# A change to a kernel

A Trainium2 kernel in raw Bass. Each change is traced through the code before it is run; then its result is given, and at the end why.

## The inputs

From the reference program:

~~~python
kernel_name = 'mk_vit_tower_cls_d1_tok_img256_r4_5b6f8b'
~~~

The reference program's inputs, by name, type and shape:

~~~text
x: float32 [64, 1, 112, 112]
cls_tok: float32 [1, 1, 64]
L0_tok_W: float32 [7, 64]
L0_tok_b: float32 [64]
L0_attn_qkv_w: float32 [192, 64]
L0_attn_qkv_b: float32 [192]
L0_attn_proj_w: float32 [64, 64]
L0_attn_proj_b: float32 [64]
L0_attn_logit_scale: float32 [8]
L0_attn_mlp1_w: float32 [96, 2]
L0_attn_mlp1_b: float32 [96]
L0_attn_mlp2_w: float32 [8, 96]
L0_attn_mlp2_b: float32 [8]
L0_ffn_Wq_pk: float32 [64, 512]
L0_ffn_pk_keys: float32 [2, 64, 8, 32]
L0_ffn_Wq: float32 [64, 512]
L0_ffn_keys_table: float32 [32768, 64]
L0_ffn_values_table: float32 [32768, 64]
L0_ffn_Wo: float32 [512, 64]
~~~

## The kernel

This version passes the check below. Parts that the changes do not touch are left out, as marked.

~~~python
from contextlib import ExitStack
import numpy as np
import concourse.bass as bass
from concourse import mybir
F32 = mybir.dt.float32
F32R = mybir.dt.float32r
ALU = mybir.AluOpType
ACT = mybir.ActivationFunctionType
AX = mybir.AxisListType
B, IMG, C = 64, 112, 64
GRID = 8
L = GRID * GRID + 1
H, HD = 8, 8
META = 96
NK, DK, TOPK = 64, 32, 16
NB = 8
T = NB * L
ITERS = B // NB
HALF = T // 2
TT, NT = T // 5, 5
CH = NK * NK // 128
UNITS = 2 * CH
SLOTS = UNITS // 2
RING = 6
R0 = 4
R1 = 3
NCAND = R0 * TOPK + (TOPK - R0) * R1
LOWEST = -3.0e38
MASKED = -1.0e30
EXP_CAP = 80.0
ROUNDING = 2.0 ** -20
EPS = 1e-5
SCALE2 = float(C) ** -0.5
ROWS = 24
MAPS, TOK, LN1, QK, VAL, NRM, ATT = ROWS + 2, ROWS + 4, ROWS + 6, ROWS + 16, ROWS + 20, ROWS + 22, ROWS + 30
TASKS, PERIOD = 2 * NB, 6
PROJ = ATT + TASKS * PERIOD + 11
LN2 = PROJ + 4
def shape_constants():
    def resize(n):
        scale = n / GRID
        x = (np.arange(GRID) + 0.5) * scale - 0.5
        w = np.maximum(0.0, 1.0 - np.abs(x[:, None] - np.arange(n)[None, :]) / scale)
        return w / w.sum(axis=1, keepdims=True)
    def haar(n):
        lo, hi = np.zeros((n // 2, n)), np.zeros((n // 2, n))
        i = np.arange(n // 2)
        lo[i, 2 * i] = lo[i, 2 * i + 1] = hi[i, 2 * i] = 0.7071067811865476
        hi[i, 2 * i + 1] = -0.7071067811865476
        return lo, hi
# ... lines 51 to 71 left out
def build(nc, d):
    with ExitStack() as ctx:
        def sb(name, shape, dt=F32):
            return ctx.enter_context(nc.sbuf_tensor(name, shape, dt))
        pass_sems = []
        def bsem(name):
            s = ctx.enter_context(nc.semaphore(name))
            pass_sems.append(s)
            return s
        image_in = bsem("image_in")
# ... lines 82 to 92 left out
        kx_ready, s_mm, s_add, s_red, s_sub, s_exp, s_sum, s_inv = (
            bsem("kx_ready"), bsem("s_mm"), bsem("s_add"), bsem("s_red"), bsem("s_sub"), bsem("s_exp"),
            bsem("s_sum"), bsem("s_inv"))
        pt_mm, pt_out, o_mm, o_out, ot_mm, ot_out, proj_mm, h2_ready = (
            bsem("pt_mm"), bsem("pt_out"), bsem("o_mm"), bsem("o_out"), bsem("ot_mm"), bsem("ot_out"),
            bsem("proj_mm"), bsem("h2_ready"))
        front_sems = [s for s in pass_sems if s is not ln_ready]
        sc_mm, sc_out, shift_ready, z_ready, rz_ready, st_mm, hi_ready, st_ready = (
            bsem("sc_mm"), bsem("sc_out"), bsem("shift_ready"), bsem("z_ready"), bsem("rz_ready"),
            bsem("st_mm"), bsem("hi_ready"), bsem("st_ready"))
# ... lines 103 to 112 left out
        attend_sems = pass_sems[pass_sems.index(s2_mm):]
        y_mm, y_out, y_stored = bsem("y_mm"), bsem("y_out"), bsem("y_stored")
        h_moved = bsem("h_moved")
        def sem(name):
            return ctx.enter_context(nc.semaphore(name))
# ... lines 118 to 124 left out
        ident = sb("ident", [128, 128])
# ... lines 126 to 156 left out
        stat = sb("stat", [TT, 4, 4])
# ... lines 158 to 160 left out
        xf, hf = hx[0:C, :], hx[C:128, :]
        qk = sb("qk", [128, T])
# ... lines 163 to 167 left out
        inv = scratch_v[0:L, 0:NB * 128].rearrange("p (b c) -> p b c", b=NB)
        expo, pt = scratch[0:L, 0:2, :], scratch[0:L, 2:4, :]
        hid, rel, mlp1 = (wts[0:META + 1, 0, 0:2 * L - 1], wts[0:3, 1, 0:2 * L - 1],
                          wts[0:3, 2, 0:META])
        kx_t = sb("kx", [128, 2, HALF])
        kx = kx_t[0:C, :, :].rearrange("p a (h m) -> p a h m", h=H // 2)
        rows, maps = kx_t[0:IMG, 0, 0:NB * 32], kx_t[:, 1, 0:NB * GRID]
        nrm_t = sb("nrm", [L, 2 * C])
        nrm, o_tok = (nrm_t[:, :].rearrange("p (b h) -> p b h", b=NB),
                      nrm_t[:, :].rearrange("p (a c) -> p a c", a=2))
        std = sb("std", [L, NB])
        red = sb("red", [L, 2, 2, H // 2])
        ps = ctx.enter_context(nc.psum_tensor("ps", [128, 8, 512], F32))
        NA, FR, ACC, TK, AT = 3, 3, 4, 5, 6
        def pair(parts):
            return ps[0:parts, AT:AT + 2, 0:HALF]
        def halves(ap):
            return ap.rearrange("p (s t) -> p s t", s=2)
        def half(ap, s):
            return ap[:, s * HALF:(s + 1) * HALF]
        x_v = d["x"].rearrange("b c y x -> y (b c) x")
# ... lines 189 to 196 left out
        def tile_at(u, step):
            t = (u - step) // 4
            return t if (u - step) % 4 == 0 and 0 <= t < NT else None
        def task_at(q, step):
            j = (q - ATT - step) // PERIOD
            return j if (q - ATT - step) % PERIOD == 0 and 0 <= j < TASKS else None
        def slots(kind):
            for hh in range(H + (kind == "last")):
                for u in range(SLOTS):
                    ahead = hh < H and (hh == H - 1 if kind == "first" else kind == "middle" or hh < H - 1)
                    yield (hh, u, hh * SLOTS + u, kind != "first" and hh < H, kind != "last", ahead,
                           kind != "first")
        def first_tile(kind, hh):
            return 0 if kind == "first" else NT * hh
        block = ctx.enter_context(nc.Block())
        @block.sync
        def _(sp):
            sp.dma_start(image, x_v[:, 0:NB, :]).then_inc(image_in, 16)
            for tile, name in consts:
                sp.dma_start(tile, d[name]).then_inc(consts_in, 16)
            sp.dma_start(spread_f, d["spread"]).then_inc(spread_in, 16)
            for h in range(H - 2):
                sp.dma_start(table[:, h, :, :].rearrange("p c n -> p (c n)"), d["table"][:, h, :])\
                  .then_inc(tables_in[h], 16)
            sp.wait_ge(consts_in, 16 * len(consts))
            sp.wait_ge(spread_in, 16)
            sp.wait_ge(set_mm, 2)
            sp.wait_ge(set_dve, 2)
            for h in range(H - 2, H):
                sp.dma_start(table[:, h, :, :].rearrange("p c n -> p (c n)"), d["table"][:, h, :])\
                  .then_inc(tables_in[h], 16)
            sp.wait_ge(image_in, 16)
            sp.drain().then_inc(pass_end, 1)
            sp.wait_ge(pass_clear, 1)
            with sp.Fori(0, ITERS - 1) as it:
                sp.dma_start(image, x_v[:, bass.ds(it * NB + NB, NB), :]).then_inc(image_in, 16)
                sp.wait_ge(y_out, 1)
                sp.dma_start(out_v[bass.ds(it, 1), :, :, :].rearrange("i p t c -> (i p) t c"),
                             y_sb.rearrange("p (t c) -> p t c", t=NT)).then_inc(y_stored, 16)
                sp.wait_ge(y_stored, 16)
                sp.drain().then_inc(pass_end, 1)
                sp.wait_ge(pass_clear, it + 2)
                sp.nop(nofuse=True)
            for k, block_id in enumerate([ITERS - 1, 0]):
                sp.wait_ge(y_out, k + 1)
                sp.dma_start(out_v[block_id, :, :, :], y_sb.rearrange("p (t c) -> p t c", t=NT))\
                    .then_inc(y_stored, 16)
                sp.wait_ge(y_stored, 16 * (k + 1))
        @block.gpsimd
        def _(pool):
            P = nc.gpsimd
            P.memset(eps[:, :], EPS).then_inc(set_pool, 1)
            P.memset(mean[:, :], 1.0 / C).then_inc(set_pool, 1)
            P.memset(kv[:, :], 0.0).then_inc(set_pool, 1)
            P.memset(q2[:, :], 0.0).then_inc(set_pool, 1)
            P.memset(h_sb[:, :], 0.0).then_inc(set_pool, 1)
            pool.wait_ge(set_pool, 5)
            pool.wait_ge(consts_in, 16 * len(consts))
            def front(q):
                for s in range(2):
                    if q == NRM + 3 + s:
                        pool.wait_ge(nrm_inv, 1)
                        P.tensor_copy(inv[:, 4 * s:4 * s + 4, :].rearrange("p b (h d) -> p b h d", d=HD),
                                      nrm[:, 4 * s:4 * s + 4, :].unsqueeze(3).to_broadcast([L, 4, 2 * H, HD]))\
                            .then_inc(nrm_spread, 1)
                j = task_at(q, -2)
                if j is not None:
                    b, s = j // 2, j % 2
                    pool.wait_ge(qk_unit, 4)
                    if j >= 2:
                        pool.wait_ge(s_mm, j - 1)
                    P.tensor_tensor(kx[:, j % 2, :, :],
                                    xf[:, b * L:(b + 1) * L].unsqueeze(1).to_broadcast([C, H // 2, L]),
                                    head_of[0:C, 4 * s:4 * s + 4].unsqueeze(2)
                                    .to_broadcast([C, H // 2, L]), ALU.mult).then_inc(kx_ready, 1)
                j = task_at(q, 3)
                if j is not None:
                    pool.wait_ge(s_red, j + 1)
                    e = expo[:, j % 2, :].rearrange("p (h m) -> p h m", h=H // 2)
                    P.tensor_tensor(e, e, red[:, j % 2, 0, :].unsqueeze(2).to_broadcast([L, H // 2, L]),
                                    ALU.subtract).then_inc(s_sub, 1)
            def candidates(n):
                pool.wait_ge(best_ready, 6 * (n + 1))
                if n >= 1:
                    pool.wait_ge(top_ready, 5 * (n - 1) + 2)
                b0, b1 = best[:, n % 2, 0, :], best[:, n % 2, 1, :]
                P.tensor_tensor(cand[:, 0:R0 * TOPK].rearrange("p (a b) -> p a b", a=R0),
                                b0[:, 0:R0].unsqueeze(2).to_broadcast([TT, R0, TOPK]),
                                b1.unsqueeze(1).to_broadcast([TT, R0, TOPK]), ALU.add)
                P.tensor_tensor(cand[:, R0 * TOPK:NCAND].rearrange("p (a b) -> p a b", b=R1),
                                b0[:, R0:TOPK].unsqueeze(2).to_broadcast([TT, TOPK - R0, R1]),
                                b1[:, 0:R1].unsqueeze(1).to_broadcast([TT, TOPK - R0, R1]), ALU.add)\
                    .then_inc(cand_ready, 1)
# ... lines 290 to 304 left out
            def attend(hh, u):
                s = s2[0:L, :].rearrange("p (b m) -> p b m", b=NB)
                if u == 5:
                    pool.wait_ge(s2_red, hh + 1)
                    P.tensor_tensor(s, s, red2[:, 0, :].unsqueeze(2).to_broadcast([L, NB, L]), ALU.subtract)\
                        .then_inc(s2_sub, 1)
                if u == 10:
                    pool.wait_ge(s2_inv, hh + 1)
                    P.tensor_tensor(s, s, red2[:, 1, :].unsqueeze(2).to_broadcast([L, NB, L]), ALU.mult)\
                        .then_inc(p2_ready, 1)
            def run(kind):
                for hh, u, q, dense, front_on, ahead, behind in slots(kind):
                    n0 = first_tile(kind, hh)
                    if ahead and tile_at(u, 4) is not None:
                        candidates(n0 + tile_at(u, 4))
                    if ahead and tile_at(u, 10) is not None:
                        threshold(n0 + tile_at(u, 10))
                    if behind:
                        attend(hh, u)
                    if front_on:
                        front(q)
                    if kind == "middle" and hh == H - 1 and u == 0:
                        pool.wait_ge(ln_ready, 4)
                        for s in front_sems:
                            pool.sem_clear(s)
                    if kind == "middle" and hh == H - 1 and u == 30:
                        pool.wait_ge(q2_out, H)
                        for s in attend_sems:
                            pool.sem_clear(s)
            def clear(kind):
                early = front_sems + attend_sems if kind == "middle" else []
                for s in pass_sems:
                    if s not in early:
                        pool.sem_clear(s)
                pool.nop().then_inc(pass_clear, 1)
            run("first")
            pool.wait_ge(pass_end, 4)
            pool.nop(nofuse=True)
            clear("first")
            with pool.Fori(0, ITERS - 1) as it:
                run("middle")
                pool.wait_ge(pass_end, it * 4 + 8)
                pool.nop(nofuse=True)
                clear("middle")
            run("last")
        @block.tensor
        def _(pe):
            mm = nc.tensor.matmul
            tr = nc.tensor.transpose
            pe.wait_ge(consts_in, 16 * len(consts))
            mm(ps[0:META, 0, 0:2 * L - 1], mlp1, rel, start=True, stop=True).then_inc(set_mm, 1)
            for g in range(2 * H):
                last = mm(ps[0:C, 2 + g // 8, (g % 8) * NK:(g % 8 + 1) * NK], pk_q[:, g, :], pk_k[:, g, :],
# ... lines 358 to 367 left out
            def layernorm(q, n, start):
                for s in range(2):
                    if q == start + 2 * s:
                        if s == 1:
                            pe.wait_ge(cen_out, 2 * n + 1)
                        elif n == 0:
                            pe.wait_ge(h1_ready, 1)
                            pe.wait_ge(cls_set, 1)
                        else:
                            pe.wait_ge(h2_ready, 2)
                        mm(ps[0:C, FR, 0:HALF], center, half(hf, s), start=True, stop=True).then_inc(cen_mm, 1)
                    if q == start + 6 + 2 * s:
                        if s == 0:
                            pe.wait_ge(inv_ready, n + 1)
                        else:
                            pe.wait_ge(ln_ready, 2 * n + 1)
                        for b in range(4):
                            last = mm(ps[0:C, FR, b * L:(b + 1) * L],
                                      std[:, 4 * s + b:4 * s + b + 1].to_broadcast([L, C]), ident[0:L, 0:L],
                                      start=True, stop=True)
                        last.then_inc(inv_mm, 1)
                if q == start + 4:
                    pe.wait_ge(sq_ready, 2 * n + 2)
                    pe.wait_ge(cen_out, 2 * n + 2)
                    for b in range(NB):
                        last = mm(ps[0:L, FR, b:b + 1], sq[0:C, b * L:(b + 1) * L], mean[:, :],
                                  start=True, stop=True)
                    last.then_inc(var_mm, 1)
            def front(q):
                if q == ROWS:
                    pe.wait_ge(image_in, 16)
                    for b in range(NB):
                        last = mm(ps[0:IMG, FR, b * 32:(b + 1) * 32], image[:, b, :], filters[:, :],
                                  start=True, stop=True)
                    last.then_inc(rows_mm, 1)
# ... lines 403 to 415 left out
                for s in range(2):
                    if q == QK + 2 * s:
                        pe.wait_ge(ln_ready, 2)
                        if s == 1:
                            pe.wait_ge(qk_out, 1)
                        mm(ps[0:128, FR, 0:HALF], w_qk[:, :], half(xf, s), start=True, stop=True).then_inc(qk_mm, 1)
                if q == VAL:
                    pe.wait_ge(qk_out, 2)
# ... lines 424 to 434 left out
                for s in range(2):
                    if q == NRM + 4 + 2 * s:
                        pe.wait_ge(nrm_spread, s + 1)
                        if s == 1:
                            pe.wait_ge(qk_unit, 2)
                        for b in range(4):
                            last = mm(ps[0:128, FR, b * L:(b + 1) * L],
                                      inv[:, 4 * s + b, :],
                                      ident[0:L, 0:L], start=True, stop=True)
                        last.then_inc(nrm_turned, 1)
                j = task_at(q, 0)
                if j is not None:
                    b = j // 2
                    pe.wait_ge(kx_ready, j + 1)
                    if j == 1:
                        pe.wait_ge(s_add, 1)
                    if j >= 2:
                        pe.wait_ge(o_out, j - 1)
                    mm(ps[0:L, FR, 0:HALF], qk[0:C, b * L:(b + 1) * L], kx[:, j % 2, :, :]
                       .rearrange("p h m -> p (h m)"), start=True, stop=True).then_inc(s_mm, 1)
                j = task_at(q, 8)
                if j is not None:
                    pe.wait_ge(s_exp, j + 1)
                    if j < TASKS - 1:
                        pe.wait_ge(s_add, j + 2)
                    else:
                        pe.wait_ge(o_out, TASKS - 1)
                    for h in range(4):
                        last = tr(ps[0:L, FR, h * L:(h + 1) * L], expo[:, j % 2, h * L:(h + 1) * L],
                                  ident[0:L, 0:L])
                    last.then_inc(pt_mm, 1)
                j = task_at(q, 15)
                if j is not None and j % 2 == 1:
                    pe.wait_ge(o_out, j + 1)
                    pe.wait_ge(pt_out, min(j + 2, TASKS))
                    tr(ps[0:C, FR, 0:L], o_tok[:, (j // 2) % 2, :], ident[0:L, 0:L]).then_inc(ot_mm, 1)
                j = task_at(q, 10)
                if j is not None:
                    b, s = j // 2, j % 2
                    pe.wait_ge(pt_out, j + 1)
                    if j >= 2:
                        pe.wait_ge(ot_out, j // 2 if s == 0 else (j - 1) // 2)
                    for h in range(4):
                        last = mm(ps[0:L, FR, h * HD:(h + 1) * HD], pt[:, j % 2, h * L:(h + 1) * L],
                                  vf[:, b, (4 * s + h) * HD:(4 * s + h + 1) * HD], start=True, stop=True)
                    last.then_inc(o_mm, 1)
                for s in range(2):
                    if q == PROJ + 2 * s:
                        pe.wait_ge(ot_out, NB)
                        if s == 1:
                            pe.wait_ge(h2_ready, 1)
                        mm(ps[C:128, FR, 0:HALF], w_proj[:, :], half(xf, s), start=True, stop=True)\
                            .then_inc(proj_mm, 1)
                layernorm(q, 1, LN2)
            def scores(n, h, t):
                if n >= 1:
                    pe.wait_ge(sc_out, n)
                if n % NT >= 4 or n >= NT:
                    pe.wait_ge(st_ready, n - n % NT + max(0, n % NT - 3))
                if h == H:
                    pe.wait_ge(ln_ready, 4)
                src = xf if h == H else xh
                mm(ps[0:TT, TK, 0:128], src[:, t * TT:(t + 1) * TT], w_sim[:, h % H, :],
                   start=True, stop=True).then_inc(sc_mm, 1)
            def turn_scores(n):
                pe.wait_ge(sc_shifted, n + 1)
                pe.wait_ge(rz_ready, n + 1)
                pe.wait_ge(sc_out, n - n % NT + min(n % NT + 4, NT))
                if n >= 1:
                    pe.wait_ge(st_ready, n)
                tr(ps[0:128, TK, 128:128 + TT], sc[:, n % 4, :], ident[0:TT, 0:TT])
                mm(ps[0:128, TK, 256:256 + TT], stat[:, n % 4, 3:4].to_broadcast([TT, 128]), ident[0:TT, 0:TT],
                   start=True, stop=True).then_inc(st_mm, 1)
            def spread_scores(g):
                h, w = g // UNITS, g % UNITS
                s, c = w // CH, w % CH
                if w == 0 and h > 0:
                    pe.wait_ge(st_ready, NT * h)
                if g >= NA:
                    pe.wait_ge(w_ready, g - NA + 1)
                k = spread[:, c * 128:(c + 1) * 128]
                o = ps[0:128, g % NA, 0:HALF]
                mm(o, k, half(st_hi[:, h % 2, :], s), start=True, stop=False)
                mm(o, k, half(st_lo[:, h % 2, :], s), start=False, stop=True).then_inc(a_ready, 1)
            def add_rows(g):
                h, c = g // UNITS, g % CH
                pe.wait_ge(w_ready, g + 1)
                if g % UNITS == 0:
                    pe.wait_ge(tables_in[h], 16)
                if c == 0 and g > 0:
                    pe.wait_ge(kv_ready, g // CH)
                mm(ps[0:128, ACC, 0:HALF], table[:, h, c, :], wts[:, g % RING, :],
                   start=(c == 0), stop=(c == CH - 1)).then_inc(out_done, 1)
            def attend(hh, u):
                if u == 2:
                    if hh > 0:
                        pe.wait_ge(q2_out, hh)
                        pe.wait_ge(kv_ready, 2 * hh)
                    for b in range(NB):
                        last = mm(ps[0:L, AT + b // 4, (b % 4) * L:(b % 4 + 1) * L], q2[:, b * L:(b + 1) * L],
                                  kv[0:C, b * L:(b + 1) * L], start=True, stop=True)
                    last.then_inc(s2_mm, 1)
                if u == 12:
                    pe.wait_ge(p2_ready, hh + 1)
                    for b in range(NB):
                        last = tr(ps[0:L, AT + b // 4, (b % 4) * L:(b % 4 + 1) * L],
                                  s2[0:L, b * L:(b + 1) * L], ident[0:L, 0:L])
                    last.then_inc(pt2_mm, 1)
                if u == 14:
                    pe.wait_ge(pt2_out, hh + 1)
                    for b in range(NB):
                        last = tr(ps[0:L, AT, b * C:(b + 1) * C], kv[C:128, b * L:(b + 1) * L],
                                  ident[C:128, C:128])
                    last.then_inc(v2_mm, 1)
                if u == 16:
                    pe.wait_ge(v2_out, hh + 1)
                    for b in range(NB):
                        last = mm(ps[0:C, AT + b // 4, (b % 4) * L:(b % 4 + 1) * L], v2[:, b, :],
                                  pt2[:, b * L:(b + 1) * L], start=True, stop=True)
                    last.then_inc(o2_mm, 1)
                if u == 18:
                    pe.wait_ge(o2_out, hh + 1)
                    for s in range(2):
                        last = mm(ps[0:C, AT + s, 0:HALF], w_o2[:, (hh - 1) % H, :], half(o2, s),
                                  start=True, stop=True)
                    last.then_inc(ffn_mm, 1)
                if u == 20 and hh % H == 0:
                    pe.wait_ge(ffn_added, hh + 1)
                    for t in range(NT):
                        last = tr(ps[0:TT, AT, t * C:(t + 1) * C], h_sb[:, t * TT:(t + 1) * TT], ident[0:C, 0:C])
                    last.then_inc(y_mm, 1)
                if u == 28 and hh < H:
                    pe.wait_ge(ffn_added, hh + 1)
                    pe.wait_ge(y_out, 1)
                    for s in range(2):
                        last = mm(ps[0:C, AT + s, 0:HALF], w_q2[:, hh * C:(hh + 1) * C], half(xh, s),
                                  start=True, stop=True)
                    last.then_inc(q2_mm, 1)
            def run(kind):
                if kind != "first":
                    spread_scores(0)
                    spread_scores(1)
                for hh, u, q, dense, front_on, ahead, behind in slots(kind):
                    n0 = first_tile(kind, hh)
                    if dense:
                        spread_scores(2 * q + 2) if 2 * q + 2 < H * UNITS else None
                        add_rows(2 * q - 1) if q > 0 else None
                    if ahead and tile_at(u, 0) is not None:
                        scores(n0 + tile_at(u, 0), hh + 1, tile_at(u, 0))
                    if ahead and tile_at(u, 13) is not None:
                        turn_scores(n0 + tile_at(u, 13))
                    if behind:
                        attend(hh, u)
                    if front_on:
                        front(q)
                    if dense:
                        spread_scores(2 * q + 3) if 2 * q + 3 < H * UNITS else None
                        add_rows(2 * q)
                    if dense and q == H * SLOTS - 1:
                        add_rows(2 * q + 1)
            run("first")
# ... lines 596 to 603 left out
        def _(act):
            A = nc.scalar.activation
# ... lines 606 to 608 left out
            A(w_sim[:, :, :].rearrange("p h n -> p (h n)"),
              ps[0:C, 2:4, :].rearrange("p a n -> p (a n)"), ACT.Copy).then_inc(set_act, 1)
            act.wait_ge(set_mm, 3)
            A(pos_bias[:, :, 0:NK], ps[0:L, 4, :].rearrange("p (m h) -> p h m", h=H), ACT.Copy)\
# ... lines 613 to 618 left out
            def layernorm(q, n, start):
                for s in range(2):
                    if q == start + 2 * s:
                        act.wait_ge(cen_mm, 2 * n + s + 1)
                        A(half(sq[0:C, :], s), ps[0:C, FR, 0:HALF], ACT.Square).then_inc(sq_ready, 1)
                if q == start + 4:
                    act.wait_ge(var_mm, n + 1)
                    A(std[:, :], ps[0:L, FR, 0:NB], ACT.Sqrt, bias=eps[0:L, 0:1]).then_inc(std_ready, 1)
            def front(q):
                if q == ROWS:
                    act.wait_ge(rows_mm, 1)
                    A(rows, ps[0:IMG, FR, 0:NB * 32], ACT.Copy).then_inc(rows_out, 1)
                if q == MAPS:
                    act.wait_ge(maps_mm, 1)
                    A(maps, ps[0:128, FR, 0:NB * GRID], ACT.Copy).then_inc(maps_out, 1)
                if q == TOK:
                    act.wait_ge(tok_mm, 1)
                    act.wait_ge(cls_set, 1)
                if TOK <= q < TOK + 2:
                    h_tok = hf.rearrange("p (b n) -> p b n", b=NB)[:, :, 1:L]\
                        .rearrange("p b (i j) -> p j b i", j=GRID)
                    tok = ps[C:128, FR, :].rearrange("p (j b i) -> p j b i", j=GRID, b=NB)
                    for j in range(4 * (q - TOK), 4 * (q - TOK) + 4):
                        last = A(h_tok[:, j, :, :], tok[:, j, :, :], ACT.Identity, bias=tok_b)
                    if q == TOK + 1:
                        last.then_inc(h1_ready, 1)
                layernorm(q, 0, LN1)
                for s in range(2):
                    if q == QK + 2 * s:
                        act.wait_ge(qk_mm, s + 1)
                        A(half(qk[:, :], s), ps[0:128, FR, 0:HALF], ACT.Identity, bias=b_qk[:, 0:1])\
                            .then_inc(qk_out, 1)
                    if q == QK + 2 * s + 1:
                        act.wait_ge(qk_out, s + 1)
                        A(half(sq, s), half(qk[:, :], s), ACT.Square).then_inc(qk_sq, 1)
                if q == NRM:
                    act.wait_ge(nrm_mm, 1)
                    A(nrm.rearrange("p b h -> p (b h)"), ps[0:L, FR, 0:2 * C], ACT.Sqrt).then_inc(nrm_ready, 1)
                j = task_at(q, 4)
                if j is not None:
                    act.wait_ge(s_sub, j + 1)
                    A(expo[:, j % 2, :], expo[:, j % 2, :], ACT.Exp).then_inc(s_exp, 1)
                j = task_at(q, 8)
                if j is not None:
                    act.wait_ge(pt_mm, j + 1)
                    if j >= 2:
                        act.wait_ge(o_mm, j - 1)
                    A(pt[:, j % 2, :], ps[0:L, FR, 0:HALF], ACT.Copy).then_inc(pt_out, 1)
                j = task_at(q, 15)
                if j is not None and j % 2 == 1:
                    act.wait_ge(ot_mm, j // 2 + 1)
                    A(xf[:, (j // 2) * L:(j // 2 + 1) * L], ps[0:C, FR, 0:L], ACT.Copy).then_inc(ot_out, 1)
                layernorm(q, 1, LN2)
            def scores(n):
                act.wait_ge(sc_mm, n + 1)
                if n >= 4:
                    act.wait_ge(st_mm, n - 3)
                A(sc[:, n % 4, :], ps[0:TT, TK, 0:128], ACT.Copy).then_inc(sc_out, 1)
            def partition_sum(n):
                act.wait_ge(shift_ready, n + 1)
                A(cand_e[:, :], top[:, n % 4, 0:TOPK], ACT.Exp, bias=stat[:, n % 4, 1:2],
                  accum_out=stat[:, n % 4, 2:3]).then_inc(z_ready, 1)
            def turned_scores(n, h, t):
                act.wait_ge(st_mm, n + 1)
                if h >= 2 and t == 0:
                    act.wait_ge(kv_ready, 2 * h - 2)
                A(rz_row[:, h % 2, t * TT:(t + 1) * TT], ps[0:128, TK, 256:256 + TT], ACT.Copy)
                A(st_hi[:, h % 2, t * TT:(t + 1) * TT], ps[0:128, TK, 128:128 + TT], ACT.Copy)\
                    .then_inc(hi_ready, 1)
            def exp_unit(g):
                act.wait_ge(a_ready, g + 1)
                if g >= RING:
                    act.wait_ge(out_done, g - RING + 1)
                A(wts[:, g % RING, :], ps[0:128, g % NA, 0:HALF], ACT.Exp).then_inc(e_ready, 1)
            def attend(hh, u):
                if u == 7:
                    act.wait_ge(s2_sub, hh + 1)
                    A(s2[0:L, :], s2[0:L, :], ACT.Exp).then_inc(s2_exp, 1)
                if u == 12:
                    act.wait_ge(pt2_mm, hh + 1)
                    A(halves(pt2[:, :]), pair(L), ACT.Copy).then_inc(pt2_out, 1)
                if u == 14:
                    act.wait_ge(v2_mm, hh + 1)
                    A(v2.rearrange("p b c -> p (b c)"), ps[0:L, AT, :], ACT.Copy).then_inc(v2_out, 1)
                if u == 16:
                    act.wait_ge(o2_mm, hh + 1)
                    A(halves(o2[:, :]), pair(C), ACT.Copy).then_inc(o2_out, 1)
                if u == 20 and hh % H == 0:
                    act.wait_ge(y_mm, hh // H + 1)
                    A(y_sb, ps[0:TT, AT, 0:NT * C], ACT.Copy).then_inc(y_out, 1)
                if u == 28 and hh < H:
                    act.wait_ge(q2_mm, hh + 1)
                    A(halves(q2[:, :]), pair(C), ACT.Copy, scale=SCALE2).then_inc(q2_out, 1)
            def run(kind):
                for hh, u, q, dense, front_on, ahead, behind in slots(kind):
                    n0 = first_tile(kind, hh)
                    if dense:
                        exp_unit(2 * q)
                        exp_unit(2 * q + 1)
                    if ahead and tile_at(u, 0) is not None:
                        scores(n0 + tile_at(u, 0))
                    if ahead and tile_at(u, 11) is not None:
                        partition_sum(n0 + tile_at(u, 11))
                    if ahead and tile_at(u, 13) is not None:
                        turned_scores(n0 + tile_at(u, 13), 0 if kind == "first" else hh + 1, tile_at(u, 13))
                    if behind:
                        attend(hh, u)
                    if front_on:
                        front(q)
            run("first")
            act.drain().then_inc(pass_end, 1)
            act.wait_ge(pass_clear, 1)
            with act.Fori(0, ITERS - 1) as it:
                run("middle")
                act.drain().then_inc(pass_end, 1)
# ... lines 734 to 736 left out
        def _(dve):
            V = nc.vector
# ... lines 739 to 745 left out
            def layernorm(q, n, start):
                for s in range(2):
                    if q == start + 2 * s + 1:
                        dve.wait_ge(sq_ready, 2 * n + s + 1)
                        V.tensor_copy(half(xf, s), ps[0:C, FR, 0:HALF]).then_inc(cen_out, 1)
                    if q == start + 7 + 2 * s:
                        dve.wait_ge(inv_mm, 2 * n + s + 1)
                        V.tensor_tensor(half(xf, s), ps[0:C, FR, 0:HALF], half(xf, s), ALU.mult)\
                            .then_inc(ln_ready, 1)
                if q == start + 5:
                    dve.wait_ge(std_ready, n + 1)
                    V.reciprocal(std[:, :], std[:, :]).then_inc(inv_ready, 1)
            def front(q):
                if q == ROWS:
                    V.tensor_copy(hf.rearrange("p (b n) -> p b n", b=NB)[:, :, 0:1],
                                  cls_tok.unsqueeze(1).to_broadcast([C, NB, 1])).then_inc(cls_set, 1)
                layernorm(q, 0, LN1)
                if q == VAL + 1:
                    dve.wait_ge(v_mm, 1)
                    V.tensor_tensor(vf[:, :, :], ps[0:L, FR, :].rearrange("p (b c) -> p b c", b=NB),
                                    b_v[:, :].unsqueeze(1).to_broadcast([L, NB, C]), ALU.add).then_inc(v_out, 1)
                if q == NRM + 1:
                    dve.wait_ge(nrm_ready, 1)
# ... lines 769 to 779 left out
                            .then_inc(qk_unit, 1)
                j = task_at(q, 1)
                if j is not None:
                    dve.wait_ge(s_mm, j + 1)
                    if j >= 2:
                        dve.wait_ge(pt_mm, j - 1)
                    V.tensor_tensor(expo[:, j % 2, :], ps[0:L, FR, 0:HALF],
                                    pos_bias[:, 4 * (j % 2):4 * (j % 2) + 4, :].rearrange("p h m -> p (h m)"),
                                    ALU.add).then_inc(s_add, 1)
                j = task_at(q, 2)
                if j is not None:
                    dve.wait_ge(s_add, j + 1)
                    V.tensor_reduce(red[:, j % 2, 0, :], expo[:, j % 2, :].rearrange("p (h m) -> p h m", h=4),
                                    AX.X, ALU.max).then_inc(s_red, 1)
# ... lines 794 to 803 left out
                if j is not None:
                    b, s = j // 2, j % 2
                    dve.wait_ge(o_mm, j + 1)
                    dve.wait_ge(s_inv, j + 1)
                    if b >= 2:
                        dve.wait_ge(ot_mm, b - 1)
                    V.tensor_tensor(o_tok[:, b % 2, s * 32:s * 32 + 32].rearrange("p (h d) -> p h d", h=4),
                                    ps[0:L, FR, 0:32].rearrange("p (h d) -> p h d", h=4),
                                    red[:, j % 2, 1, :].unsqueeze(2).to_broadcast([L, 4, HD]), ALU.mult)\
                        .then_inc(o_out, 1)
                for s in range(2):
                    if q == PROJ + 2 * s + 1:
                        dve.wait_ge(proj_mm, s + 1)
                        V.scalar_tensor_tensor(out=half(hf, s), in0=ps[C:128, FR, 0:HALF], scalar=b_proj,
# ... lines 818 to 835 left out
            def top24(n, step):
                if step == 0:
                    dve.wait_ge(cand_ready, n + 1)
                    if n >= 4:
                        dve.wait_ge(st_mm, n - 3)
                    V.tensor_reduce(stat[:, n % 4, 0:1], best[:, n % 2, :, :].rearrange("p s k -> p (s k)"),
                                    AX.X, ALU.max, apply_absolute_value=True)
# ... lines 843 to 851 left out
            def invert_sum(n):
                dve.wait_ge(z_ready, n + 1)
                V.reciprocal(stat[:, n % 4, 3:4], stat[:, n % 4, 2:3]).then_inc(rz_ready, 1)
            def low_part(n, h, t):
                dve.wait_ge(hi_ready, n + 1)
                V.tensor_tensor(st_lo[:, h % 2, t * TT:(t + 1) * TT], ps[0:128, TK, 128:128 + TT],
                                st_hi[:, h % 2, t * TT:(t + 1) * TT].bitcast(F32), ALU.subtract)\
                    .then_inc(st_ready, 1)
            def mask_unit(g):
                dve.wait_ge(e_ready, g + 1)
                V.scalar_tensor_tensor(out=wts[:, g % RING, :], in0=ps[0:128, g % NA, 0:HALF], scalar=0.0,
                                       in1=wts[:, g % RING, :], op0=ALU.is_ge, op1=ALU.mult).then_inc(w_ready, 1)
            def take_sum(k):
                h, s = k // 2, k % 2
                dve.wait_ge(out_done, CH * (k + 1))
                if s == 0:
                    dve.wait_ge(v2_mm, h + 1)
                V.tensor_tensor(half(kv[:, :], s), ps[0:128, ACC, 0:HALF], half(rz_row[:, h % 2, :], s), ALU.mult)\
                    .then_inc(kv_ready, 1)
            def attend(hh, u):
                s = s2[0:L, :].rearrange("p (b m) -> p b m", b=NB)
                if u == 3:
                    dve.wait_ge(s2_mm, hh + 1)
                    if hh == 1:
                        dve.wait_ge(y_stored, 16)
                    for k in range(2):
                        last = V.tensor_tensor(
                            s[:, 4 * k:4 * k + 4, :], ps[0:L, AT + k, 0:HALF].rearrange("p (b m) -> p b m", b=4),
                            causal[:, :].unsqueeze(1).to_broadcast([L, 4, L]), ALU.add)
                    last.then_inc(s2_add, 1)
                if u == 4:
                    dve.wait_ge(s2_add, hh + 1)
                    V.tensor_reduce(red2[:, 0, :], s, AX.X, ALU.max).then_inc(s2_red, 1)
                if u == 8:
                    dve.wait_ge(s2_exp, hh + 1)
                    V.tensor_reduce(red2[:, 1, :], s, AX.X, ALU.add).then_inc(s2_sum, 1)
                if u == 9:
                    dve.wait_ge(s2_sum, hh + 1)
                    V.reciprocal(red2[:, 1, :], red2[:, 1, :]).then_inc(s2_inv, 1)
                if u == 19:
                    dve.wait_ge(ffn_mm, hh + 1)
                    if hh == 1:
                        dve.wait_ge(h_moved, 1)
                    V.tensor_tensor(halves(h_sb[:, :]), pair(C), halves(h_sb[:, :]), ALU.add)\
                        .then_inc(ffn_added, 1)
                if u == 21 and hh == 0:
                    dve.wait_ge(y_mm, 1)
                    V.tensor_copy(h_sb[:, :], hf).then_inc(h_moved, 1)
            def run(kind):
                for hh, u, q, dense, front_on, ahead, behind in slots(kind):
                    n0 = first_tile(kind, hh)
                    g = 2 * q
                    if dense:
                        mask_unit(g)
                    if behind and hh <= H and g > 0 and g % CH == 0 and g <= H * UNITS:
                        take_sum(g // CH - 1)
                    if dense:
                        mask_unit(g + 1)
                    if ahead:
                        h = 0 if kind == "first" else hh + 1
                        if tile_at(u, 14) is not None:
                            low_part(n0 + tile_at(u, 14), h, tile_at(u, 14))
                        if tile_at(u, 12) is not None:
                            invert_sum(n0 + tile_at(u, 12))
                        for step in reversed(range(5)):
                            if tile_at(u, 5 + step) is not None:
                                top24(n0 + tile_at(u, 5 + step), step)
                        for step in (1, 2, 3):
                            if tile_at(u, step) is not None:
                                best16(n0 + tile_at(u, step), step)
                    if behind:
                        attend(hh, u)
                    if front_on:
                        front(q)
                    if kind != "last" and hh == H - 1 and u == 30:
                        dve.wait_ge(ln_ready, 4)
                        if kind == "middle":
                            dve.wait_ge(q2_mm, H)
                        V.tensor_copy(xh[:, :], xf)
                if kind == "middle":
                    take_sum(2 * H - 1)
# ... lines 933 to 940 left out
def kernel(x, cls_tok, L0_tok_W, L0_tok_b, L0_attn_qkv_w, L0_attn_qkv_b, L0_attn_proj_w, L0_attn_proj_b,
# ... lines 942 to 972 left out
    for name, v in f.items():
        v = np.ascontiguousarray(v)
        arrays[f"in_{name}"] = v
        dram[name] = nc.dram_tensor(f"in_{name}", v.shape, mybir.dt.from_np(v.dtype), kind="ExternalInput").ap()
    dram["out"] = nc.dram_tensor("out", (B, L, C), F32, kind="ExternalOutput").ap()
# ... lines 978 to 981 left out
~~~

## The check

Each version is built for the chip and then run in the instruction-level simulator with its race detector on. The run must end, and the outputs must be finite and agree with the reference within bounds. A version can fail by a data race, a semaphore race, a deadlock, NaN or inf, wrong values, a read of memory that it has not written, or a refusal by the build. The simulator fills memory that was never written with NaN and refuses most reads of bytes that still belong to an earlier tile. The race detector takes semaphore waits and drains, with what follows from them, as order. Queue order serves between TensorE's matmuls and transposes, except in the row-tile case below; on another engine it does not order a compute instruction's write after an earlier compute instruction's read, whatever the distance. It also counts as data races, when nothing orders them, two engines on one PSUM bank and 32-partition quadrant, reads included; two matmuls from different row tiles of one tiling mode into one bank and quadrant; and two Pool instructions in which different Q7 cores both read or both write the same 16 partitions, the cores being counted from each operand's start partition. A wait on an engine's compute instruction covers its earlier compute instructions. Most reads of SBUF or PSUM bytes last written under another tensor's name are refused, padding included.

## Change 1, to the kernel above

~~~diff
--- before.py
+++ after.py
@@ -179,6 +179,8 @@
         red = sb("red", [L, 2, 2, H // 2])
         ps = ctx.enter_context(nc.psum_tensor("ps", [128, 8, 512], F32))
         NA, FR, ACC, TK, AT = 3, 3, 4, 5, 6
+        def bank(stage, kind):
+            return {"scores": 0, "weights": FR, "output": 1, "turned": 2}[stage] if kind == "first" else FR
         def pair(parts):
             return ps[0:parts, AT:AT + 2, 0:HALF]
         def halves(ap):
@@ -252,7 +254,7 @@
             P.memset(h_sb[:, :], 0.0).then_inc(set_pool, 1)
             pool.wait_ge(set_pool, 5)
             pool.wait_ge(consts_in, 16 * len(consts))
-            def front(q):
+            def front(q, kind):
                 for s in range(2):
                     if q == NRM + 3 + s:
                         pool.wait_ge(nrm_inv, 1)
@@ -322,8 +324,8 @@
                     if behind:
                         attend(hh, u)
                     if front_on:
-                        front(q)
-                    if kind == "middle" and hh == H - 1 and u == 0:
+                        front(q, kind)
+                    if kind != "last" and hh == H - 1 and u == 0:
                         pool.wait_ge(ln_ready, 4)
                         for s in front_sems:
                             pool.sem_clear(s)
@@ -331,8 +333,8 @@
                         pool.wait_ge(q2_out, H)
                         for s in attend_sems:
                             pool.sem_clear(s)
-            def clear(kind):
-                early = front_sems + attend_sems if kind == "middle" else []
+            def clear():
+                early = front_sems + attend_sems
                 for s in pass_sems:
                     if s not in early:
                         pool.sem_clear(s)
@@ -340,12 +342,12 @@
             run("first")
             pool.wait_ge(pass_end, 4)
             pool.nop(nofuse=True)
-            clear("first")
+            clear()
             with pool.Fori(0, ITERS - 1) as it:
                 run("middle")
                 pool.wait_ge(pass_end, it * 4 + 8)
                 pool.nop(nofuse=True)
-                clear("middle")
+                clear()
             run("last")
         @block.tensor
         def _(pe):
@@ -382,9 +384,8 @@
                         else:
                             pe.wait_ge(ln_ready, 2 * n + 1)
                         for b in range(4):
-                            last = mm(ps[0:C, FR, b * L:(b + 1) * L],
-                                      std[:, 4 * s + b:4 * s + b + 1].to_broadcast([L, C]), ident[0:L, 0:L],
-                                      start=True, stop=True)
+                            last = tr(ps[0:C, FR, b * L:(b + 1) * L],
+                                      std[:, 4 * s + b:4 * s + b + 1].to_broadcast([L, C]), ident[0:L, 0:L])
                         last.then_inc(inv_mm, 1)
                 if q == start + 4:
                     pe.wait_ge(sq_ready, 2 * n + 2)
@@ -393,7 +394,8 @@
                         last = mm(ps[0:L, FR, b:b + 1], sq[0:C, b * L:(b + 1) * L], mean[:, :],
                                   start=True, stop=True)
                     last.then_inc(var_mm, 1)
-            def front(q):
+            def front(q, kind):
+                alone = kind == "first"
                 if q == ROWS:
                     pe.wait_ge(image_in, 16)
                     for b in range(NB):
@@ -438,44 +440,51 @@
                         if s == 1:
                             pe.wait_ge(qk_unit, 2)
                         for b in range(4):
-                            last = mm(ps[0:128, FR, b * L:(b + 1) * L],
-                                      inv[:, 4 * s + b, :],
-                                      ident[0:L, 0:L], start=True, stop=True)
+                            last = tr(ps[0:128, FR, b * L:(b + 1) * L], inv[:, 4 * s + b, :], ident[0:L, 0:L])
                         last.then_inc(nrm_turned, 1)
                 j = task_at(q, 0)
                 if j is not None:
                     b = j // 2
                     pe.wait_ge(kx_ready, j + 1)
-                    if j == 1:
-                        pe.wait_ge(s_add, 1)
-                    if j >= 2:
+                    if j >= 1 and (alone or j == 1):
+                        pe.wait_ge(s_add, j)
+                    if j >= 2 and not alone:
                         pe.wait_ge(o_out, j - 1)
-                    mm(ps[0:L, FR, 0:HALF], qk[0:C, b * L:(b + 1) * L], kx[:, j % 2, :, :]
+                    mm(ps[0:L, bank("scores", kind), 0:HALF], qk[0:C, b * L:(b + 1) * L], kx[:, j % 2, :, :]
                        .rearrange("p h m -> p (h m)"), start=True, stop=True).then_inc(s_mm, 1)
                 j = task_at(q, 8)
                 if j is not None:
                     pe.wait_ge(s_exp, j + 1)
-                    if j < TASKS - 1:
+                    if j >= 1 and alone:
+                        pe.wait_ge(pt_out, j)
+                    elif not alone and j < TASKS - 1:
                         pe.wait_ge(s_add, j + 2)
-                    else:
+                    elif not alone:
                         pe.wait_ge(o_out, TASKS - 1)
                     for h in range(4):
-                        last = tr(ps[0:L, FR, h * L:(h + 1) * L], expo[:, j % 2, h * L:(h + 1) * L],
-                                  ident[0:L, 0:L])
+                        last = tr(ps[0:L, bank("weights", kind), h * L:(h + 1) * L],
+                                  expo[:, j % 2, h * L:(h + 1) * L], ident[0:L, 0:L])
                     last.then_inc(pt_mm, 1)
                 j = task_at(q, 15)
                 if j is not None and j % 2 == 1:
                     pe.wait_ge(o_out, j + 1)
-                    pe.wait_ge(pt_out, min(j + 2, TASKS))
-                    tr(ps[0:C, FR, 0:L], o_tok[:, (j // 2) % 2, :], ident[0:L, 0:L]).then_inc(ot_mm, 1)
+                    if j >= 3 and alone:
+                        pe.wait_ge(ot_out, j // 2)
+                    if not alone:
+                        pe.wait_ge(pt_out, min(j + 2, TASKS))
+                    tr(ps[0:C, bank("turned", kind), 0:L], o_tok[:, (j // 2) % 2, :], ident[0:L, 0:L])\
+                        .then_inc(ot_mm, 1)
                 j = task_at(q, 10)
                 if j is not None:
                     b, s = j // 2, j % 2
                     pe.wait_ge(pt_out, j + 1)
-                    if j >= 2:
+                    if j >= 1 and alone:
+                        pe.wait_ge(o_out, j)
+                    if j >= 2 and not alone:
                         pe.wait_ge(ot_out, j // 2 if s == 0 else (j - 1) // 2)
                     for h in range(4):
-                        last = mm(ps[0:L, FR, h * HD:(h + 1) * HD], pt[:, j % 2, h * L:(h + 1) * L],
+                        last = mm(ps[0:L, bank("output", kind), h * HD:(h + 1) * HD],
+                                  pt[:, j % 2, h * L:(h + 1) * L],
                                   vf[:, b, (4 * s + h) * HD:(4 * s + h + 1) * HD], start=True, stop=True)
                     last.then_inc(o_mm, 1)
                 for s in range(2):
@@ -503,8 +512,8 @@
                 if n >= 1:
                     pe.wait_ge(st_ready, n)
                 tr(ps[0:128, TK, 128:128 + TT], sc[:, n % 4, :], ident[0:TT, 0:TT])
-                mm(ps[0:128, TK, 256:256 + TT], stat[:, n % 4, 3:4].to_broadcast([TT, 128]), ident[0:TT, 0:TT],
-                   start=True, stop=True).then_inc(st_mm, 1)
+                tr(ps[0:128, TK, 256:256 + TT], stat[:, n % 4, 3:4].to_broadcast([TT, 128]), ident[0:TT, 0:TT])\
+                    .then_inc(st_mm, 1)
             def spread_scores(g):
                 h, w = g // UNITS, g % UNITS
                 s, c = w // CH, w % CH
@@ -586,7 +595,7 @@
                     if behind:
                         attend(hh, u)
                     if front_on:
-                        front(q)
+                        front(q, kind)
                     if dense:
                         spread_scores(2 * q + 3) if 2 * q + 3 < H * UNITS else None
                         add_rows(2 * q)
@@ -624,7 +633,7 @@
                 if q == start + 4:
                     act.wait_ge(var_mm, n + 1)
                     A(std[:, :], ps[0:L, FR, 0:NB], ACT.Sqrt, bias=eps[0:L, 0:1]).then_inc(std_ready, 1)
-            def front(q):
+            def front(q, kind):
                 if q == ROWS:
                     act.wait_ge(rows_mm, 1)
                     A(rows, ps[0:IMG, FR, 0:NB * 32], ACT.Copy).then_inc(rows_out, 1)
@@ -663,11 +672,11 @@
                     act.wait_ge(pt_mm, j + 1)
                     if j >= 2:
                         act.wait_ge(o_mm, j - 1)
-                    A(pt[:, j % 2, :], ps[0:L, FR, 0:HALF], ACT.Copy).then_inc(pt_out, 1)
+                    A(pt[:, j % 2, :], ps[0:L, bank("weights", kind), 0:HALF], ACT.Copy).then_inc(pt_out, 1)
                 j = task_at(q, 15)
                 if j is not None and j % 2 == 1:
                     act.wait_ge(ot_mm, j // 2 + 1)
-                    A(xf[:, (j // 2) * L:(j // 2 + 1) * L], ps[0:C, FR, 0:L], ACT.Copy).then_inc(ot_out, 1)
+                    A(xf[:, (j // 2) * L:(j // 2 + 1) * L], ps[0:C, bank("turned", kind), 0:L], ACT.Copy).then_inc(ot_out, 1)
                 layernorm(q, 1, LN2)
             def scores(n):
                 act.wait_ge(sc_mm, n + 1)
@@ -724,7 +733,7 @@
                     if behind:
                         attend(hh, u)
                     if front_on:
-                        front(q)
+                        front(q, kind)
             run("first")
             act.drain().then_inc(pass_end, 1)
             act.wait_ge(pass_clear, 1)
@@ -755,7 +764,7 @@
                 if q == start + 5:
                     dve.wait_ge(std_ready, n + 1)
                     V.reciprocal(std[:, :], std[:, :]).then_inc(inv_ready, 1)
-            def front(q):
+            def front(q, kind):
                 if q == ROWS:
                     V.tensor_copy(hf.rearrange("p (b n) -> p b n", b=NB)[:, :, 0:1],
                                   cls_tok.unsqueeze(1).to_broadcast([C, NB, 1])).then_inc(cls_set, 1)
@@ -783,7 +792,7 @@
                     dve.wait_ge(s_mm, j + 1)
                     if j >= 2:
                         dve.wait_ge(pt_mm, j - 1)
-                    V.tensor_tensor(expo[:, j % 2, :], ps[0:L, FR, 0:HALF],
+                    V.tensor_tensor(expo[:, j % 2, :], ps[0:L, bank("scores", kind), 0:HALF],
                                     pos_bias[:, 4 * (j % 2):4 * (j % 2) + 4, :].rearrange("p h m -> p (h m)"),
                                     ALU.add).then_inc(s_add, 1)
                 j = task_at(q, 2)
@@ -808,7 +817,7 @@
                     if b >= 2:
                         dve.wait_ge(ot_mm, b - 1)
                     V.tensor_tensor(o_tok[:, b % 2, s * 32:s * 32 + 32].rearrange("p (h d) -> p h d", h=4),
-                                    ps[0:L, FR, 0:32].rearrange("p (h d) -> p h d", h=4),
+                                    ps[0:L, bank("output", kind), 0:32].rearrange("p (h d) -> p h d", h=4),
                                     red[:, j % 2, 1, :].unsqueeze(2).to_broadcast([L, 4, HD]), ALU.mult)\
                         .then_inc(o_out, 1)
                 for s in range(2):
@@ -922,7 +931,7 @@
                     if behind:
                         attend(hh, u)
                     if front_on:
-                        front(q)
+                        front(q, kind)
                     if kind != "last" and hh == H - 1 and u == 30:
                         dve.wait_ge(ln_ready, 4)
                         if kind == "middle":
~~~

### Trace

1. The hunks, in order.
 - `bank(stage, kind)` is added. In the first pass scores go to bank 0, weights to bank 3, output to bank 1, turned to bank 2; in every other pass all go to FR = 3.
 - Pool: `front(q, kind)` only gains an argument.
 - Pool: the clear of `front_sems` at hh = 7, u = 0 now also runs in "first".
 - Pool: `clear()` now always skips `front_sems + attend_sems`.
 - PE: the `inv_mm` matmuls on `std`, the `nrm_turned` matmuls on `inv` and the `st_mm` matmul on `stat` become transposes.
 - PE tasks: the banks move in the first pass, and the waits are chosen by `alone` (`s_add`, `o_out`, `pt_out`, `ot_out`).
 - ACT: the `pt` and `xf` copies take their bank from `bank(stage, kind)`; of the two only the bank of `xf` moves.
 - DVE: the `expo` add and the `o_tok` multiply read the moved banks.

2. Bank agreement. Scores are written and read with `bank("scores", kind)`, weights with `bank("weights", kind)`, and output and turned likewise. PE writes and ACT or DVE reads name the same bank in each pass, so no reader looks at a stale bank.

3. Do banks 0, 1 and 2 still carry setup data in the first pass? Setup puts `set_mm` results in bank 0 and in banks 2 and up, and ACT copies `ps[0:C, 2:4, :]` early. The first turned write waits for `o_out` 2, which follows ACT's `pt_out`; a wait on an ACT instruction covers its earlier ones. The bank-0 reader is partly left out. The first score write waits `kx_ready` 1, hence `qk_unit` 4, which follows earlier DVE and ACT work. In the first pass `dense` is false, so `spread_scores` does not use banks 0 to 2. Tile scoring uses TK = 5. The next user of bank 0, `spread_scores(0)`, stands in the middle pass, behind the pass barrier.

4. Score bank in the first pass. At j = 0 there is no wait beyond `kx_ready` 1. At j = 1 PE waits `s_add` 1, and at j = 7 it waits `s_add` 7, the DVE read of task 6. At j = 15 it waits `s_add` 15. Each write of bank 0 follows the previous read.

5. Weights bank 3. Task 0 waits `s_exp` 1, which follows `qk_unit` 4 through `kx_ready`, so the norm work is done with FR. Task 7 waits `pt_out` 7 and task 15 waits `pt_out` 15. The projection at q = 161 waits `ot_out` 8, and the ACT copies of `pt` precede that. Bank 3 is ordered.

6. Output bank 1: task j waits `o_out` j, the read of task j−1. Turned bank 2: at j = 3 the wait is `ot_out` 1, and at j = 15 `ot_out` 7. Both hold.

7. What did the dropped `pe.wait_ge(o_out, j - 1)` at the score matmul also protect? `red[:, j % 2, 1, :]` is read by the `o_tok` multiply of task j−2 and rewritten for task j. The rewriting lines are partly left out. The multiply is issued before the DVE of task j reaches `dve.wait_ge(s_add, j + 1)`. That is a wait on DVE's own later instruction, so it covers the multiply. `expo[:, j % 2]` against the PE transpose is held by `dve.wait_ge(pt_mm, j - 1)`. Against the pool subtract and the ACT exp it is held through `s_exp` in front of that transpose. `kx` is held by `s_mm` j−1, `pt` by `o_mm` j−1, and `o_tok` by `ot_mm` b−1.

8. The transposes. `out = in.T @ identity` is what the old matmuls computed with `in` as the stationary operand. `std` broadcast to [65, 64] gives [64, 65]; `stat` broadcast to [104, 128] gives [128, 104]. `ps`, `ident`, `std` and `stat` are fp32, and the Trainium skill's PSUM page says a transpose writes its input dtype. The half-word hazard is for 1- and 2-byte elements only. The dtype of `inv` rests on a left-out line. The values stay the same.

9. The semaphore clears in the first pass. LN2 = 165, so `front` ends at q = 174. The clear stands at q = 224, after `pool.wait_ge(ln_ready, 4)`. Which semaphores does it hit? `image_in = bsem("image_in")` is the first entry of `pass_sems`, and `front_sems = [s for s in pass_sems if s is not ln_ready]` keeps it.

10. Who waits on those semaphores in the first pass? PE, ACT and DVE waits feed the chain `inv_mm` → `ln_ready` 4. For example ACT's `var_mm` wait precedes `std_ready`, then `inv_ready`, then `inv_mm`. Those are ordered before the clear. PE's `pe.wait_ge(image_in, 16)` at q = 24 also lies in that chain, so the DMA increments are ordered too.

11. SP has another wait on it. After the tables it runs `sp.wait_ge(image_in, 16)` and then `sp.drain().then_inc(pass_end, 1)`. Does anything order this wait before the pool's `sem_clear(image_in)`? The only signal SP sends after the wait is `pass_end`, and pool waits `pass_end` 4 after `run("first")`, below the new clear. The table DMAs are issued before the SP wait, so their completion says nothing about it. `ln_ready` 4 depends on the image data and the compute engines, not on SP passing its wait. Before the change, `clear("first")` stood after `pass_end` 4, and that ordered it. In the middle pass SP has no `image_in` wait, so the same early clear was clean there. The question ends in a fault: the clear and the SP wait are unordered. Were SP late enough, it would find 0 and never signal `pass_end`; that needs an unlikely schedule.

12. `attend_sems` in the first pass: `behind` is false, so the printed `attend` increments none of them. Leaving them uncleared changes nothing. `ln_ready` and the y semaphores are still cleared in `clear()`.

13. Weighing. The bank moves and transposes close on the printed lines. The early clear of `image_in` against SP's wait is unordered on every schedule, and a detector reports it even though the wait normally passes long before. A hang is only a remote schedule of the same fault. The forecast is a semaphore race on `image_in` in the first pass.

Verdict before the run: it fails with a semaphore race (chance of passing: 7 in 100).

### Result

The version failed with a semaphore race.

~~~text
SemaphoreRace: Pool (I-217) clears semaphore 100:image_in from 16 to 0 and is not ordered after SP (I-89)'s wait for it >= 16, which this update can make false again: on hardware the wait may pass before that, after it, or never.
~~~

## Trying a fix

Step 11 found this fault: Pool's clear (I-217) takes 100:image_in from 16 to 0, unordered after SP's wait (I-89). That wait is not needed; PE's `image_in` wait already orders DMA before clear, as in middle passes. Dropping it keeps the early clear.

~~~diff
--- before.py
+++ after.py
@@ -228,5 +228,4 @@
                 sp.dma_start(table[:, h, :, :].rearrange("p c n -> p (c n)"), d["table"][:, h, :])\
                   .then_inc(tables_in[h], 16)
-            sp.wait_ge(image_in, 16)
             sp.drain().then_inc(pass_end, 1)
             sp.wait_ge(pass_clear, 1)
~~~

No SP wait on `image_in` remains to be made false. The 16 increments are counted by PE's wait at `q == ROWS`, which leads through the matmuls to `ln_ready` 4 and then the clear; the next image load still follows `pass_clear`. The remaining risk is a data race that the first message hid, in the moved banks or around `expo` and `red`, whose lines are partly left out. The printed waits make that the smaller chance. Chance of passing: 85 in 100.

The patched version passed the check.

The run confirms that with SP's wait gone the check finds no race, and the moved banks and the clears raise nothing behind it; the patched version was not run on a chip. The patch cures the fault: PE still counts the load before the clear, and no other order is lost. It gives up nothing of the change. A mend in Pool's clear, leaving `image_in` for after `pass_end`, would also serve.

## Why change 1 failed

The rule that decides comes from the message: a clear must be ordered after every wait that it can make false, and not only after the increments. In the kernel before the change, the first clear stood in `clear("first")`, behind `pool.wait_ge(pass_end, 4)`, which SP's signal after its wait feeds.

On a chip the engines are independent processors, as the Trainium skill's architecture page says. If SP came late it would find 0, never signal `pass_end`, and Pool would hang. SP's earlier waits are met during setup, so that is unlikely; not run on a chip.

The trace in hindsight. Step 11 decided it. Step 9's numbers recount: LN2 = 165, the last front step 174, the clear at q = 224. The patched version keeps the bank moves, the new waits, the transposes and the uncleared `attend_sems`, so steps 2 to 8 and 12 agree with its pass in the simulator. Left-out lines carried part of step 3 (the reader of bank 0), step 7 (the rewrite of `red`) and step 8 (the dtype of `inv`).

To carry over. When a group of semaphores is cleared earlier, or in one more pass, list every engine that waits on each of them in that pass, the DMA-issuing queue included. Check that the condition in front of the clear follows each such wait, and not only the increments.
